# A change to a kernel

A Trainium2 kernel in Tile. Each change is traced through the code before it is run; then its result is given, and at the end why.

## The inputs

From the reference program:

~~~python
kernel_name = 'mk_xattn_ffn_d2_seqx_r4_43a457'
~~~

The reference program's inputs, by name, type and shape:

~~~text
x: float32 [16, 256, 256]
ctx_1024: float32 [16, 256, 256]
L0_xattn_igate_w: float32 [8, 768]
L0_xattn_igate_b: float32 [8]
L0_xattn_fgate_w: float32 [8, 768]
L0_xattn_fgate_b: float32 [8]
L0_xattn_ln_scale: float32 [256]
L0_ffn_gate_w: float32 [16, 256]
L0_ffn_Wg: float32 [16, 512, 256]
L0_ffn_Wu: float32 [16, 512, 256]
L0_ffn_Wd: float32 [16, 256, 512]
L0_ffn_Ws_g: float32 [512, 256]
L0_ffn_Ws_u: float32 [512, 256]
L0_ffn_Ws_d: float32 [256, 512]
L1_ffn_Wg: float32 [256, 8]
L1_ffn_bg: float32 [8]
L1_ffn_W1: float32 [8, 256, 1024]
L1_ffn_b1: float32 [8, 1024]
L1_ffn_W2: float32 [8, 1024, 256]
L1_ffn_b2: float32 [8, 256]
L1_ffn_gamma: float32 [256]
L1_ffn_beta: float32 [256]
~~~

## The kernel

This version passes the check below. Parts that the changes do not touch are left out, as marked.

~~~python
from contextlib import ExitStack
import concourse.bass as bass
import concourse.tile as tile
from concourse import mybir
from concourse.masks import make_identity
from concourse._compat import with_exitstack
# ... lines 7 to 12 stand in the diff
AX = mybir.AxisListType
PSUM = bass.MemoryType.PSUM
P = 128
B, S, D = 16, 256, 256
HB = B // 2
NT = B * S // P
NH, DH = 8, 32
E0, F0, CAP = 16, 512, 32
E1, H1 = 8, 1024
LN_EPS = 1e-5
CELL_EPS = 1e-6
BIG = 1e30
TT = 256
NJ = B * S * 2 // TT + E1 - 1
NU = B * S * 2 // TT + E1 // 2
NE = -((E1 * (TT - 1) - B * S) // TT)
RS = B * S
XROWS = E1 * RS + E1 * TT
INIT = 512
# ... lines 32 to 36 left out
PK = PK_B2 + D
LOWEST = -3e38
ENGINES = {getattr(mybir.EngineType, e) for e in ("PE", "Activation", "DVE", "SP")}
@with_exitstack
def xattn_ffn_kernel(ctx: ExitStack, tc: tile.TileContext, ins, out: bass.AP):
    nc = tc.nc
    x_d, ctx_d, ctxT_d = ins["x"], ins["ctx"], ins["ctxT"]
    const = ctx.enter_context(tc.tile_pool(name="const", bufs=1))
    stat = ctx.enter_context(tc.tile_pool(name="stat", bufs=2))
    xs = const.tile([P, NT, D], F32, name="xs")
# ... lines 47 to 49 left out
    ident = const.tile([P, P], F32, name="ident")
    make_identity(nc, ident)
    causal = const.tile([P, 3, P], F32, name="causal")
    nc.vector.memset(causal, 1.0)
    for k in (0, 2):
        nc.gpsimd.affine_select(
# ... lines 56 to 65 stand in the diff
                   allow_small_or_imprecise_dtypes=True)
    before_m = const.tile([P, P], F32, name="before_m")
    nc.vector.memset(before_m, 1.0)
    nc.gpsimd.affine_select(
        out=before_m, in_=before_m, pattern=[[1, P]], base=-1, channel_multiplier=-1,
        compare_op=ALU.is_ge, fill=0.0,
    )
    ones_m = const.tile([P, P], F32, name="ones_m")
    nc.vector.memset(ones_m, 1.0)
    idf = const.tile([P, NT], F32, name="idf")
    nc.gpsimd.iota(idf, pattern=[[P, NT]], base=0, channel_multiplier=1,
                   allow_small_or_imprecise_dtypes=True)
    dram = ctx.enter_context(tc.tile_pool(name="dram", bufs=1, space=DRAM))
# ... lines 79 to 96 left out
    def blank_rows(n, behind=None):
        for _ in range(n):
            store = next(blanks, None)
            if store is not None and behind is not None:
                tc.add_manual_dep(
                    store.ins, behind.ins.name,
                    mybir.DependencyInfo(mybir.DependencyClass.NoSync,
                                         mybir.DependencyReason.DATA),
                    reason="not before the loads of this batch",
                )
# ... lines 107 to 113 left out
    base = const.tile([P, 2], F32, name="base")
# ... lines 115 to 122 left out
    wg = const.tile([P, 2, E1], F32, name="wg1")
    bg = const.tile([P, E1], F32, name="bg1")
    nc.sync.dma_start(wg, ins["Wg1"].rearrange("(c p) e -> p c e", p=P))
    nc.sync.dma_start(bg, ins["bg"].partition_broadcast(P))
    gam = const.tile([P, D], F32, name="gam")
# ... lines 128 to 133 stand in the diff
        ve = stat.tile([P, n], F32, tag="rv_ve", name=f"{name}_ve", padded_shape=[P, NT])
        nc.vector.tensor_scalar(ve, var, eps, None, ALU.add)
        hi = stat.tile([P, n], I32, tag="rv_hi", name=f"{name}_hi", padded_shape=[P, NT])
        nc.vector.tensor_scalar(hi, ve.bitcast(I32), 1, None, ALU.logical_shift_right)
        if pool is None:
            r = stat.tile([P, n], F32, tag="rv_r", name=f"{name}_r", padded_shape=[P, NT])
        else:
            r = pool.tile([P, n], F32, tag=f"rv_{name[:2]}", name=f"{name}_r", bufs=4,
                          padded_shape=[P, 8])
        nc.vector.tensor_scalar(r.bitcast(I32), hi, -1.0, float(0x5F3759DF), ALU.mult, ALU.add)
        t = stat.tile([P, n], F32, tag="rv_t", name=f"{name}_t", padded_shape=[P, NT])
        for _ in range(3):
            nc.vector.scalar_tensor_tensor(t, r, -0.5, r, ALU.mult, ALU.mult)
            nc.vector.tensor_tensor(t, t, ve, ALU.mult)
            nc.vector.scalar_tensor_tensor(r, t, 1.5, r, ALU.add, ALU.mult)
        return r
    def stats(mv, i, src):
        st = stat.tile([P, 6], F32, tag="bnst", name="bnst", bufs=6)
        nc.vector.bn_stats(st, src)
        nc.vector.bn_aggr(mv[:, i, :], st)
    def new_mv(name):
        return stat.tile([P, NT, 2], F32, tag="mv", name=name)
# ... lines 156 to 178 stand in the diff
        nc.vector.memset(cneg, 0.0)
        nc.gpsimd.affine_select(
            out=cneg, in_=cneg, pattern=[[1, P]], base=0, channel_multiplier=-1,
            compare_op=ALU.is_ge, fill=-BIG,
# ... lines 183 to 185 left out
        nc.gpsimd.affine_select(
            out=bmk, in_=bmk, pattern=[[-DH, 4], [0, DH]], base=0, channel_multiplier=1,
            compare_op=ALU.is_ge, fill=0.0,
        )
        nc.gpsimd.affine_select(
# ... lines 191 to 222 stand in the diff
                    stats(mv1, i, xs[:, 8 * k + i, :])
                r1 = rsqrt_v(mv1[:, :, 1], 8, f"r1_{k}")
                nr1 = gp.tile([P, 8], F32, tag="nr1", name=f"nr1_{k}", bufs=2)
                nc.vector.scalar_tensor_tensor(nr1, mv1[:, :, 0], -1.0, r1, ALU.mult, ALU.mult)
                for b in range(4 * k, 4 * k + 4):
# ... lines 228 to 230 left out
                    nc.scalar.activation(q[:, 1, :], xs[:, 2 * b + 1, :], AF.Identity,
                                         bias=nr1[:, i + 1 : i + 2], scale=r1[:, i + 1 : i + 2])
                    pt = ps_t.tile([P, 2, S], F32, tag="pt", name=f"pt_{b}")
                    for c in range(2):
                        for th in range(2):
                            nc.tensor.transpose(
# ... lines 237 to 252 stand in the diff
            nc.scalar.activation(gs.rearrange("p b s -> p (b s)"),
                                 gps.rearrange("p k c -> p (k c)"), AF.Identity, bias=gb)
            g_d = dram.tile([2, P, S], F32, name="g_d")
            for j in range(4):
# ... lines 257 to 264 left out
            nc.sync.dma_start(ig, g_d[0])
            ef = gp.tile([P, S], F32, name="ef")
            nc.vector.scalar_tensor_tensor(ef, fg, -1.0, fg, ALU.mult, ALU.min)
            nc.scalar.activation(ef, ef, AF.Exp)
# ... lines 269 to 274 stand in the diff
            nc.vector.tensor_tensor(aa, ig, cs, ALU.subtract)
            Mx = gp.tile([P, S], F32, name="Mx")
# ... lines 277 to 299 stand in the diff
            for th in range(2):
                nc.tensor.transpose(pw[:, 1, th * P : (th + 1) * P], nm[:, th * P : (th + 1) * P],
                                    ident)
# ... lines 303 to 349 stand in the diff
                    bmk.rearrange("p j e -> p (j e)").unsqueeze(1).to_broadcast([P, 2, P]),
                    ALU.mult, ALU.mult,
                )
                zc = zcs[b % 2]
                for c in range(2):
                    nc.vector.scalar_tensor_tensor(
# ... lines 356 to 402 stand in the diff
                        if th:
                            for j in range(4):
                                rows = slice(DH * j, DH * (j + 1))
                                nc.tensor.matmul(hT[rows, c, cols], bd[:, c, rows], qg[:, c, :],
                                                 start=True, stop=False)
                        for j in range(4):
                            rows = slice(DH * j, DH * (j + 1))
                            nc.tensor.matmul(
                                hT[rows, c, cols],
# ... lines 412 to 421 stand in the diff
                        if i < 4:
                            lhs, rhs = sel[:, i, :], ct[:, j, i, :]
# ... lines 424 to 513 stand in the diff
    hid = work.enter_context(tc.tile_pool(name="e_hid", bufs=2, reuse_waits="tile"))
# ... lines 515 to 537 stand in the diff
        for f in fns:
            m, f = f if isinstance(f, tuple) else (1, f)
            after(n, f, *args)
# ... lines 541 to 543 left out
        for fn, args in later.pop(now[0], []):
# ... lines 545 to 554 left out
    nc.sync.dma_start(wsg, ins["Ws_gT"].rearrange("(c p) f -> p c f", p=P))
    nc.sync.dma_start(wsu, ins["Ws_uT"].rearrange("(c p) f -> p c f", p=P))
    nc.sync.dma_start(wsd, ins["Ws_dT"].rearrange("(c p) d -> p c d", p=P))
# ... lines 558 to 585 stand in the diff
                nc.tensor.transpose(pt[:, k, :], h2[:, k, c * P : (c + 1) * P], ident)
            if c == 0:
                nc.scalar.copy(h2T_of(g)[:, c], pt)
            else:
                nc.vector.tensor_copy(h2T_of(g)[:, c], pt)
    def logits(g):
        if g % 4 == 0:
            lgs[g // 4] = ps_t.tile([P, 512], F32, tag="pt", name=f"lg_{g // 4}")
# ... lines 594 to 606 left out
        pl = ps_a.tile([P, 2, 2, 4, 32], F32, tag="pa", name=f"lt_{hb}")
# ... lines 608 to 640 left out
            ps = ps_a.tile([P, 2, P], F32, tag="pa", name=f"scT_{hb}", padded_shape=[P, 4, P])
# ... lines 642 to 658 left out
        for k, src in enumerate((ix, ch["w"])):
# ... lines 660 to 671 left out
        at = tp.tile([P, 2, E0], F32, tag="at", name=f"at_{hb}", bufs=1)
# ... lines 673 to 680 left out
        four = slice(4 * g, 4 * g + 4)
# ... lines 682 to 731 left out
        pt = ps_t.tile([P, 2, 2, P], F32, tag="pt", name=f"xt_{k}")
# ... lines 733 to 791 left out
    def fetch_1(p, at):
# ... lines 793 to 797 left out
        for b in (2 * p, 2 * p + 1):
            kT = cp.tile([P, 2, S], F32, tag="kT", name=f"kT_{b}", bufs=2)
            nc.sync.dma_start(kT, ctxT_d[b].rearrange("(c p) s -> p c s", p=P))
            at["kT"].append(kT)
    def stats_of(p, at, name):
        at["mv"] = mv = tp.tile([P, 4, 2], F32, tag=name, name=f"{name}_{p}")
        for k in range(4):
            stats(mv, k, xs[:, 4 * p + k, :])
# ... lines 806 to 812 stand in the diff
            nc.scalar.activation(outs[k], xs[:, 4 * p + k, :], AF.Identity,
                                 bias=nr[:, k : k + 1], scale=r[:, k : k + 1])
    def attend_3(p, at):
# ... lines 816 to 820 left out
            kk = ps_a.tile([P, 4, P], F32, tag="pa", name=f"kk_{b}")
# ... lines 822 to 831 left out
    def attend_4(p, at):
        for m in range(2):
            sm, q = at["sm"][m], at["q"][m]
            pp = ps_a.tile([P, 2, D], F32, tag="pa", name=f"pp_{2 * p + m}")
# ... lines 836 to 838 left out
            nc.vector.tensor_tensor(q, q, pp, ALU.add)
            two = slice(4 * p + 2 * m, 4 * p + 2 * m + 2)
            nc.vector.tensor_tensor(xs[:, two, :], xs[:, two, :], q, ALU.add)
# ... lines 842 to 848 stand in the diff
        normalized(p, at, [sts[k // 2][:, k % 2, 0, 0:D] for k in range(4)])
        for m in range(2):
            two = slice(4 * p + 2 * m, 4 * p + 2 * m + 2)
            in_turn(nc.gpsimd.tensor_copy(sts[m][:, :, :, D + 1],
                                          idf[:, two].unsqueeze(2).to_broadcast([P, 2, 2])))
# ... lines 854 to 856 left out
    def attend_8(p, at):
        sts = at["st"]
# ... lines 859 to 861 left out
            pt = ps_a.tile([P, 2, 2, P], F32, tag="pa", name=f"nt_{b}")
# ... lines 863 to 870 left out
        four = slice(4 * p, 4 * p + 4)
        nc.sync.dma_start(res_v[:, four, :], xs[:, four, :])
    def attend_9(p, at):
        lps = ps_a.tile([P, 4, E1], F32, tag="pa", name=f"lps_{p}", padded_shape=[P, 64, E1])
# ... lines 875 to 890 left out
        nc.scalar.activation(df, df, AF.Tanh, scale=0.5)
# ... lines 892 to 905 left out
                nc.vector.tensor_scalar(at["st"][m][:, :, k, D], df[:, 2 * m : 2 * m + 2], sign,
                                        1.0, ALU.mult, ALU.add)
    def attend_11(p, at):
        nonlocal run
        oh, ms, sts = at["oh"], at["ms"], at["st"]
        rk = ps_a.tile([P, 5, E1], F32, tag="pa", name=f"rk_{p}", padded_shape=[P, 64, E1])
# ... lines 912 to 956 left out
    def table(half):
# ... lines 958 to 968 left out
        tiles = tp.tile([P, E1], F32, name=f"tiles{half}", bufs=1)
        nc.vector.tensor_reduce(tiles, cmp, AX.X, ALU.add)
        step = tiles
        if not whole:
            nc.vector.tensor_tensor(tiles, tiles, done[:, 0:E1], ALU.subtract)
            step = tp.tile([P, E1], F32, name="step", bufs=1)
# ... lines 975 to 981 stand in the diff
                         padded_shape=[P, NJ - NE, E1])
        nc.vector.tensor_tensor(
            behind, upto.unsqueeze(1).to_broadcast([P, n, E1]),
            iota_s[:, 0:n].unsqueeze(2).to_broadcast([P, n, E1]), ALU.is_le,
# ... lines 986 to 1038 left out
        load = nc.sync.dma_start(x, xg_d[bass.ds(r, TT), :].rearrange("(h p) c -> p h c", p=P))
# ... lines 1040 to 1047 left out
        wb = wp.tile([P, PK - PK_B1], F32, tag="wb", name=f"wb_{j}", bufs=4)
        wts[k] = w1, w2, wb
        rows = bass.ds(e * P, P)
# ... lines 1051 to 1060 left out
        (w, _, wb), xT = wts[k], xTs.pop(k)
# ... lines 1062 to 1076 left out
        (_, w, wb), x = wts.pop(k), xs_of.pop(j)
# ... lines 1078 to 1103 left out
        group = group_of(j)
        at, j, n = ats[j], group[0], len(group)
        old = j < NE
        number, other = at[:, 0 : 2 * n, 0], at[:, 0 : 2 * n, 1]
        def new(name, shape=(), dt=F32):
# ... lines 1109 to 1111 left out
        step = new("step", (2 * E1,))
# ... lines 1113 to 1129 left out
        row, num, fin = (new(name, (), U32) for name in ("row", "num", "fin"))
# ... lines 1131 to 1140 left out
            sums_of[j] = sg.tile([P, 2, 2, D], F32, tag="st", name=f"sums_{j}")
        for c, src in enumerate((y_d, res_d)):
# ... lines 1143 to 1163 left out
        sums = sums_of[j]
# ... lines 1165 to 1171 left out
        sums, mv, r = sums_of.pop(j), mvs.pop(j), r5s.pop(j)
# ... lines 1173 to 1186 left out
        group = group_of(j)
# ... lines 1188 to 1219 left out
    def fetch(k, how):
        if k >= len(jobs):
            return
        if jobs[k][0] and jobs[k][1] >= known[0]:
            due.append((k, how))
        else:
            how[jobs[k][0]](k, *jobs[k][1:])
# ... lines 1227 to 1241 left out
    def job(k):
        nonlocal pending
        kind, args = jobs[k][0], jobs[k][1:]
# ... lines 1245 to 1252 left out
            fetch_w(k + 2)
        end_job()
        if k + 1 < 2 * E0:
            fetch_d(k + 1, *jobs[k + 1][1:])
# ... lines 1257 to 1270 stand in the diff
        if g < 3:
            after(3, enter_1, g + 5)
        after(4, logits, g + 4)
        shared(g)
# ... lines 1275 to 1293 left out
    more = nc.values_load(
        total[0:1, 0:1], min_val=0, max_val=NJ - NE,
        skip_runtime_bounds_check_because="the sum of at most NJ - NE tiles",
    )
# ... lines 1298 to 1341 left out
    feed, ins = {}, {}
# ... lines 1343 to 1345 left out
        ins[name] = nc.dram_tensor(f"in_{name}", v.shape, mybir.dt.from_np(v.dtype),
                                   kind="ExternalInput").ap()
# ... lines 1348 to 1352 left out
~~~

## The check

Each version is built for the chip and then run in the instruction-level simulator with its race detector on. The run must end, and the outputs must be finite and agree with the reference within bounds. A version can fail by a data race, a semaphore race, a deadlock, NaN or inf, wrong values, a read of memory that it has not written, or a refusal by the build. The simulator fills memory that was never written with NaN and refuses most reads of bytes that still belong to an earlier tile. Tile gives a tile its slot at its first write; tiles of one tag take their slots in the order in which the code first writes them, while other ready work may be reordered; a deadlock over slots is found when the kernel is built.

## Change 1, to the kernel above

~~~diff
--- before.py
+++ after.py
@@ -7,6 +7,7 @@
 F32 = mybir.dt.float32
 U32 = mybir.dt.uint32
 I32 = mybir.dt.int32
+BF16 = mybir.dt.bfloat16
 DRAM = bass.MemoryType.DRAM
 AF = mybir.ActivationFunctionType
 ALU = mybir.AluOpType
@@ -56,10 +57,8 @@
             out=causal[:, k, :], in_=causal[:, k, :], pattern=[[1, P]], base=0,
             channel_multiplier=-1, compare_op=ALU.is_ge, fill=0.0,
         )
-    ones = const.tile([P, S], F32, name="ones")
-    nc.vector.memset(ones, 1.0)
-    iota_s = const.tile([P, S], F32, name="iota_s")
-    nc.gpsimd.iota(iota_s, pattern=[[1, S]], base=0, channel_multiplier=0,
+    iota_s = const.tile([P, 64], F32, name="iota_s")
+    nc.gpsimd.iota(iota_s, pattern=[[1, 64]], base=0, channel_multiplier=0,
                    allow_small_or_imprecise_dtypes=True)
     iota_p = const.tile([P, 2], F32, name="iota_p")
     nc.gpsimd.iota(iota_p, pattern=[[P, 2]], base=0, channel_multiplier=1,
@@ -128,6 +127,8 @@
     bet = const.tile([P, D], F32, name="bet")
     nc.sync.dma_start(gam, ins["gamma"].partition_broadcast(P))
     nc.sync.dma_start(bet, ins["beta"].partition_broadcast(P))
+    lnsc = const.tile([P, D], F32, name="lnsc")
+    nc.sync.dma_start(lnsc, ins["ln_scale"].partition_broadcast(P))
     start = const.tile([P, E1], F32, name="start")
     nc.vector.tensor_scalar(start, iota_s[:, 0:E1], float(RS), None, ALU.mult)
     def rsqrt_v(var, n, name, pool=None, eps=LN_EPS):
@@ -156,23 +157,97 @@
     def normalize(dst, src, mv, r, i):
         nc.vector.tensor_scalar(dst, src, mv[:, i, 0:1], r[:, i : i + 1], ALU.subtract, ALU.mult)
     mv2 = new_mv("mv2")
+    keep = ctx.enter_context(tc.tile_pool(name="keep", bufs=1, reuse_waits="tile"))
+    sg = ctx.enter_context(tc.tile_pool(name="t_stage", bufs=6, reuse_waits="tile"))
+    h2_d = [dram.tile([HB * S, D], F32, name=f"h2_d{k}") for k in range(2)]
+    r2s, h2s, hhs = {}, {}, {}
+    front = []
+    def in_turn(*group):
+        for i in group:
+            for before in front:
+                tc.add_manual_dep(
+                    i.ins, before.ins.name,
+                    mybir.DependencyInfo(mybir.DependencyClass.NoSync,
+                                         mybir.DependencyReason.DATA),
+                    reason="the written order",
+                )
+        front[:] = group
+    def scaled(mv, name, pool):
+        n = mv.shape[1]
+        r = rsqrt_v(mv[:, :, 1], n, name, pool)
+        nr = pool.tile([P, n], F32, tag=f"n{name[:2]}", name=f"n{name}", bufs=4)
+        nc.vector.scalar_tensor_tensor(nr, mv[:, :, 0], -1.0, r, ALU.mult, ALU.mult)
+        return r, nr
+    def enter_0(k):
+        r2s[k] = scaled(mv2[:, 8 * k : 8 * k + 8, :], f"r2_{k}", keep)
+    def enter_1(g):
+        r, nr = r2s[g // 2]
+        h2s[g] = h2 = sg.tile([P, 4, D], F32, tag="st", name=f"h2_{g}")
+        for k in range(4):
+            i = 4 * g + k
+            nc.scalar.activation(h2[:, k, :], xs[:, i, :], AF.Identity,
+                                 bias=nr[:, i % 8 : i % 8 + 1], scale=r[:, i % 8 : i % 8 + 1])
+    def store_h2(g):
+        nc.sync.dma_start(
+            h2_d[g // 4][(g % 4) * 512 : (g % 4 + 1) * 512, :]
+            .rearrange("(k p) d -> p k d", p=P), h2s[g],
+        )
+    def scale_of(g):
+        hh, mvh = hhs[g]
+        hhs[g] = (hh, *scaled(mvh, f"rh_{g}", keep))
+    def layernorm(g, k):
+        hh, rh, nrh = hhs[g]
+        h = hh[k // 4][:, k % 4, :]
+        nc.scalar.activation(h, h, AF.Identity,
+                             bias=nrh[:, k : k + 1], scale=rh[:, k : k + 1])
+    def add_h(g, m):
+        h = hhs[g][0][m // 2][:, 2 * (m % 2) : 2 * (m % 2) + 2, :]
+        tok = slice(8 * g + 2 * m, 8 * g + 2 * m + 2)
+        in_turn(nc.gpsimd.tensor_tensor(
+            h, h, lnsc.unsqueeze(1).to_broadcast([P, 2, D]),
+            ALU.mult,
+        ))
+        in_turn(nc.gpsimd.tensor_tensor(xs[:, tok, :], xs[:, tok, :], h, ALU.add))
+    def stats_x(g, m):
+        for i in (8 * g + 2 * m, 8 * g + 2 * m + 1):
+            stats(mv2, i, xs[:, i, :])
+    extra = {}
+    def plan(i, place, fn, *args):
+        extra.setdefault((i, place), []).append((fn, args))
+    def extras(i, place):
+        for fn, args in extra.pop((i, place), []):
+            fn(*args)
+    for g in range(4):
+        i = 4 * g + 5
+        plan(i, 3, scale_of, g)
+        for m in range(4):
+            n = i + 1 + m // 2
+            for k in (2 * m, 2 * m + 1):
+                plan(n, 0 if k % 4 < 2 else k % 4 - 1, layernorm, g, k)
+            plan(n, 0 if m % 2 == 0 else 2, add_h, g, m)
+            plan(n + 1, 1 if m % 2 == 0 else 3, stats_x, g, m)
+        plan(i + (4 if g < 3 else 3), 3, enter_0, g)
+        if g < 2:
+            for k in range(2):
+                plan(i + 6 + k, 3, enter_1, 2 * g + k)
+                plan(i + 7 + k, 0, store_h2, 2 * g + k)
     with ExitStack() as ph:
         wide = ph.enter_context(tc.tile_pool(name="a_wide", bufs=1))
-        qT = wide.tile([P, 2, B, S], F32, name="qT")
-        ctxT = wide.tile([P, 2, B, S], F32, name="ctxT")
+        qTs = [wide.tile([P, 2, HB, S], F32, name="qT_0")]
+        La = wide.tile([P, B, 2, P], BF16, name="La")
+        Rm = [wide.tile([P, 2, 4, P], BF16, name=f"Rm_{th}") for th in range(2)]
+        qTs.append(wide.tile([P, 2, HB, S], F32, name="qT_1"))
+        def qT(b, n=1):
+            return qTs[b // HB][:, :, b % HB : b % HB + n, :]
         gw = wide.tile([P, 6, 2 * NH], F32, name="gw")
         gw4 = wide.tile([P, 4, 32], F32, name="gw4")
         gb = wide.tile([P, 1], F32, name="gb")
-        lnsc = wide.tile([P, D], F32, name="lnsc")
         nc.vector.memset(gb, 0.0)
         nc.vector.memset(gw4, 0.0)
         nc.sync.dma_start(gw, ins["gates_wT"].rearrange("(c p) g -> p c g", p=P))
         for j in range(4):
             nc.sync.dma_start(gb[32 * j : 32 * j + 2 * NH, :],
                               ins["gates_b"].rearrange("(g o) -> g o", o=1))
-        nc.sync.dma_start(lnsc, ins["ln_scale"].partition_broadcast(P))
-        for b in range(B):
-            nc.sync.dma_start(ctxT[:, :, b, :], ctxT_d[b].rearrange("(c p) s -> p c s", p=P))
         nc.vector.tensor_copy(gw4[:, 0:2, 0 : 2 * NH], gw[:, 0:2, :])
         nc.vector.tensor_tensor(gw4[:, 2:4, 0 : 2 * NH], gw[:, 2:4, :], gw[:, 4:6, :], ALU.add)
         cneg = wide.tile([P, P], F32, name="cneg")
@@ -191,32 +266,40 @@
             out=bmk, in_=bmk, pattern=[[DH, 4], [0, DH]], base=DH - 1, channel_multiplier=-1,
             compare_op=ALU.is_ge, fill=0.0,
         )
-        La = wide.tile([P, B, P], F32, name="La")
-        Rm = wide.tile([P, 4, P], F32, name="Rm")
-        nc.vector.memset(La, 1.0)
-        nc.vector.memset(Rm, 1.0)
-        for u in range(4):
-            rows = slice(32 * u, 32 * u + 32)
-            nc.gpsimd.affine_select(
-                out=La[rows], in_=La[rows], pattern=[[-1, B], [0, P]], base=-4,
-                channel_multiplier=1, compare_op=ALU.is_equal, fill=0.0,
-            )
-            nc.gpsimd.affine_select(
-                out=Rm[rows], in_=Rm[rows], pattern=[[-1, 4], [0, P]], base=0,
-                channel_multiplier=1, compare_op=ALU.is_equal, fill=0.0,
-            )
+        strips = ident.rearrange("p (h r) -> p h r", h=2)
+        ind2 = wide.tile([P, 2, B], F32, name="ind2")
+        ind = wide.tile([P, B], F32, name="ind")
+        nc.vector.tensor_reduce(ind2, strips[:, :, 12:60].rearrange("p h (i b) -> p h b i", i=3),
+                                AX.X, ALU.add)
+        nc.vector.tensor_tensor(ind, ind2[:, 0, :], ind2[:, 1, :], ALU.add)
+        nc.gpsimd.tensor_copy(La.rearrange("p b c t -> p b (c t)"),
+                              ind.unsqueeze(2).to_broadcast([P, B, 2 * P]))
+        jind = wide.tile([P, 2, 4], F32, name="jind")
+        nc.vector.tensor_reduce(jind, strips[:, :, 0:12].rearrange("p h (i j) -> p h j i", i=3),
+                                AX.X, ALU.add)
+        for th in range(2):
+            for c in range(2):
+                nc.gpsimd.tensor_copy(Rm[th][:, c],
+                                      jind[:, th, :].unsqueeze(2).to_broadcast([P, 4, P]))
+        idb = wide.tile([P, P], BF16, name="idb")
+        nc.vector.tensor_copy(idb, ident)
+        cn4 = wide.tile([P, 4, P], BF16, name="cn4")
+        nc.vector.tensor_copy(cn4, cneg.unsqueeze(1).to_broadcast([P, 4, P]))
         w1T = wide.tile([P, P], F32, name="w1T")
         nmT = wide.tile([P, 2, P], F32, name="nmT")
         sel = wide.tile([P, 4, 32], F32, name="sel")
         nc.vector.memset(sel, 0.0)
         for i in range(4):
             nc.vector.memset(sel[:, i, i : i + 1], 1.0)
-        gq = wide.tile([P, P], F32, name="gq")
+        gq_d = dram.tile([P, P], F32, name="gq_d")
         with ExitStack() as pg:
             gp = pg.enter_context(tc.tile_pool(name="g_sb", bufs=1))
             qp = pg.enter_context(tc.tile_pool(name="g_q", bufs=3))
             ps_t = pg.enter_context(tc.tile_pool(name="g_pst", bufs=3, space=PSUM))
             ps_g = pg.enter_context(tc.tile_pool(name="g_psg", bufs=1, space=PSUM))
+            ctxT = gp.tile([P, 2, B, S], F32, name="ctxT")
+            for b in range(B):
+                nc.sync.dma_start(ctxT[:, :, b, :], ctxT_d[b].rearrange("(c p) s -> p c s", p=P))
             for k in range(4):
                 mv1 = gp.tile([P, 8, 2], F32, tag="mv1", name=f"mv1_{k}", bufs=2)
                 for i in range(8):
@@ -237,16 +320,16 @@
                                 pt[:, c, th * P : (th + 1) * P], q[:, th, c * P : (c + 1) * P],
                                 ident,
                             )
-                    nc.scalar.copy(qT[:, :, b, :], pt)
+                    nc.scalar.copy(qT(b)[:, :, 0, :], pt)
             gps = ps_g.tile([P, 2, 512], F32, name="gps")
             for n in range(4):
-                src = (qT, ctxT)[n // 2]
                 for hf in range(2):
                     for j in range(4):
                         b = 4 * j + 2 * hf
                         nc.tensor.matmul(
                             gps[32 * j : 32 * j + 32, hf, :], gw4[:, n, :],
-                            src[:, n % 2, b : b + 2, :].rearrange("p b s -> p (b s)"),
+                            (ctxT[:, n % 2, b : b + 2, :] if n > 1 else qT(b, 2)[:, n])
+                            .rearrange("p b s -> p (b s)"),
                             start=(n == 0), stop=(n == 3),
                         )
             gs = gp.tile([P, 4, S], F32, name="gs")
@@ -269,6 +352,8 @@
             nc.scalar.activation(ef, ef, AF.Ln, bias=1.0)
             lf = gp.tile([P, S], F32, name="lf")
             nc.vector.scalar_tensor_tensor(lf, fg, 0.0, ef, ALU.min, ALU.subtract)
+            ones = gp.tile([P, S], F32, name="ones")
+            nc.vector.memset(ones, 1.0)
             cs = gp.tile([P, S], F32, name="cs")
             nc.vector.tensor_tensor_scan(cs, ones, lf, 0.0, ALU.mult, ALU.add)
             aa = gp.tile([P, S], F32, name="aa")
@@ -277,23 +362,34 @@
             nc.vector.tensor_tensor_scan(Mx, aa, aa, LOWEST, ALU.max, ALU.max)
             nM = gp.tile([P, S], F32, name="nM")
             nc.vector.tensor_scalar(nM, Mx, -1.0, None, ALU.mult)
-            a_d = dram.tile([2, P, S], F32, name="a_d")
-            nc.sync.dma_start(a_d[0], aa)
-            nc.sync.dma_start(a_d[1], nM)
-            for u in range(4):
-                nc.sync.dma_start(
-                    La[32 * u : 32 * u + 4, :, :],
-                    a_d[0].rearrange("(b c j) (h t) -> c h j b t", c=2, j=4, h=2)[u // 2, u % 2],
-                )
-                nc.sync.dma_start(
-                    Rm[32 * u + 4 : 32 * u + 4 + B, :, :],
-                    a_d[1].rearrange("(b c j) (h t) -> c h b j t", c=2, j=4, h=2)[u // 2, u % 2],
-                )
+            a_d = dram.tile([2, P, 3, S], BF16, name="a_d")
+            for k, v in enumerate((aa, nM)):
+                v3 = gp.tile([P, 3, S], BF16, name=f"v3_{k}")
+                rest = gp.tile([P, S], F32, name=f"rest_{k}")
+                nc.vector.tensor_copy(v3[:, 0, :], v)
+                nc.vector.tensor_tensor(rest, v, v3[:, 0, :], ALU.subtract)
+                nc.vector.tensor_copy(v3[:, 1, :], rest)
+                nc.vector.tensor_tensor(v3[:, 2, :], rest, v3[:, 1, :], ALU.subtract)
+                nc.sync.dma_start(a_d[k], v3)
+            for th in range(2):
+                for i in range(3):
+                    row = 64 * th + 4 * i
+                    nc.sync.dma_start(
+                        La[row : row + 4].rearrange("p b c t -> p (b c) t"),
+                        a_d[0].rearrange("(bc j) i (h t) -> h i j bc t", j=4, h=2)[th, i],
+                    )
+                    row = 64 * th + 12 + B * i
+                    nc.sync.dma_start(
+                        Rm[th][row : row + B].rearrange("p c j t -> p (c j) t"),
+                        a_d[1].rearrange("(b cj) i (h t) -> h i b cj t", cj=8, h=2)[th, i],
+                    )
             nm = gp.tile([P, S], F32, name="nm")
             nc.vector.tensor_tensor(nm, cs, Mx, ALU.add)
             w1 = gp.tile([P, P], F32, name="w1")
             nc.scalar.activation(w1, aa[:, 0:P], AF.Exp, bias=nM[:, P - 1 : P])
+            gq = gp.tile([P, P], F32, name="gq")
             nc.scalar.activation(gq, Mx[:, P:S], AF.Exp, bias=Mx[:, P - 1 : P], scale=-1.0)
+            nc.sync.dma_start(gq_d, gq)
             nc.scalar.activation(nm, nm, AF.Exp, scale=-1.0)
             pw = ps_t.tile([P, 2, S], F32, tag="pt", name="pw1")
             nc.tensor.transpose(pw[:, 0, 0:P], w1, ident)
@@ -303,47 +399,64 @@
             nc.vector.tensor_copy(w1T, pw[:, 0, 0:P])
             nc.vector.tensor_copy(nmT.rearrange("p t c -> p (t c)"), pw[:, 1, :])
         with ExitStack() as pa:
-            dp = pa.enter_context(tc.tile_pool(name="at_d", bufs=2))
-            cp = pa.enter_context(tc.tile_pool(name="at_c", bufs=3))
-            sp = pa.enter_context(tc.tile_pool(name="at_s", bufs=2))
-            hp = pa.enter_context(tc.tile_pool(name="at_h", bufs=3))
-            np_ = pa.enter_context(tc.tile_pool(name="at_n", bufs=2))
-            ps_a = pa.enter_context(tc.tile_pool(name="at_psa", bufs=2, space=PSUM))
-            ps_q = pa.enter_context(tc.tile_pool(name="at_psq", bufs=2, space=PSUM))
-            ps_m = pa.enter_context(tc.tile_pool(name="at_psm", bufs=2, space=PSUM))
-            dts, cts, qks, hts, nss, cks, sts = {}, {}, {}, {}, {}, {}, {}
+            pa.enter_context(tc.manual_schedule(engines=ENGINES))
+            dp = pa.enter_context(tc.tile_pool(name="at_d", bufs=3, reuse_waits="tile"))
+            cp = pa.enter_context(tc.tile_pool(name="at_c", bufs=4, reuse_waits="tile"))
+            sp = pa.enter_context(tc.tile_pool(name="at_s", bufs=2, reuse_waits="tile"))
+            np_ = pa.enter_context(tc.tile_pool(name="at_n", bufs=2, reuse_waits="tile"))
+            ps_r = pa.enter_context(tc.tile_pool(name="at_psr", bufs=1, space=PSUM))
+            ps_q = pa.enter_context(tc.tile_pool(name="at_psq", bufs=1, space=PSUM))
+            ps_h = pa.enter_context(tc.tile_pool(name="at_psh", bufs=1, space=PSUM))
+            ps_s = pa.enter_context(tc.tile_pool(name="at_pss", bufs=1, space=PSUM))
+            ps_f = pa.enter_context(tc.tile_pool(name="at_psf", bufs=1, space=PSUM))
+            kts, cks, qgs, vs, dts, sts, hts, nss, pds, qks = ({} for _ in range(10))
             zcs = [wide.tile([P, 2, 4, 32], F32, name=f"zc_{k}") for k in range(2)]
             for zc in zcs:
                 nc.gpsimd.memset(zc, 0.0)
             def fetch(b):
-                ck = cp.tile([P, 2, D], F32, tag="ck", name=f"ck_{b}")
-                load = nc.sync.dma_start(ck, ctx_d[b].rearrange("(t p) d -> p t d", p=P))
-                cks[b] = ck
-                if b > 1:
-                    blank_rows(4, load)
-            def state(b):
+                cks[b] = ck = cp.tile([P, 2, D], F32, tag="ck", name=f"ck_{b}")
+                nc.sync.dma_start(ck, ctx_d[b].rearrange("(t p) d -> p t d", p=P))
+                qgs[b] = gb_ = cp.tile([P, 2, P], F32, tag="gb", name=f"gb_{b}", bufs=3)
+                four = gq_d[b * NH : (b + 1) * NH, :].rearrange("(c j) s -> j c s", c=2)
+                for j in range(4):
+                    nc.sync.dma_start(gb_[DH * j : DH * (j + 1)],
+                                      four[j].unsqueeze(0).to_broadcast([DH, 2, P]))
+                kts[b] = kt = cp.tile([P, 2, S], F32, tag="kt", name=f"kt_{b}", bufs=3)
+                nc.sync.dma_start(kt, ctxT_d[b].rearrange("(c p) s -> p c s", p=P))
+            def prepare(b):
                 ck, pairs = cks[b], slice(b * NH, (b + 1) * NH)
-                v1 = sp.tile([P, 2, P + 4], F32, tag="v1", name=f"v1_{b}")
+                vs[b] = v1 = sp.tile([P, 2, P + 4], F32, tag="v1", name=f"v1_{b}")
                 wb = w1T[:, pairs].rearrange("p (c j) -> p c j", c=2)
                 for c in range(2):
-                    nc.gpsimd.tensor_tensor(
+                    in_turn(nc.gpsimd.tensor_tensor(
                         v1[:, c, 0:P].rearrange("p (j e) -> p j e", e=DH),
                         ck[:, 0, c * P : (c + 1) * P].rearrange("p (j e) -> p j e", e=DH),
                         wb[:, c, :].unsqueeze(2).to_broadcast([P, 4, DH]), ALU.mult,
-                    )
-                nc.gpsimd.tensor_copy(v1[:, :, P : P + 4], wb)
-                st = ps_m.tile([P, 2, 256], F32, tag="m", name=f"st_{b}")
+                    ))
+                in_turn(nc.gpsimd.tensor_copy(v1[:, :, P : P + 4], wb))
+                qg = qgs[b]
+                in_turn(nc.gpsimd.tensor_tensor(qg, qT(b)[:, :, 0, P:S], qg, ALU.mult))
+            def decay(b, u):
+                if u == 0:
+                    dts[b] = dp.tile([P, 4, 4, P], F32, tag="dt", name=f"dt_{b}")
+                ar = ps_r.tile([P, 4, P], F32, tag="ar", name=f"ar_{b}_{u}")
+                arr = ar.rearrange("p j s -> p (j s)")
+                nc.tensor.matmul(arr, idb, cn4.rearrange("p j s -> p (j s)"), start=True,
+                                 stop=False)
+                nc.tensor.matmul(arr, La[:, b, u // 2, :],
+                                 Rm[u % 2][:, u // 2].rearrange("p j s -> p (j s)"),
+                                 start=False, stop=True)
+                nc.scalar.activation(dts[b][:, :, u], ar, AF.Exp)
+            def state(b):
+                bank = ps_s.tile([P, 512], F32, tag="s", name=f"st_{b}")
+                nss[b - 1] = bank[:, 3 * P : 4 * P]
+                if b == B:
+                    return
+                st = bank[:, 0 : 2 * P + 8].rearrange("p (c e) -> p c e", c=2)
+                ck, v1 = cks[b], vs.pop(b)
                 for c in range(2):
-                    nc.tensor.matmul(st[:, c, 0 : P + 4], ck[:, 0, c * P : (c + 1) * P],
-                                     v1[:, c, :], start=True, stop=True)
-                gbc = ps_m.tile([P, 2, 256], F32, tag="m", name=f"gbc_{b}")
-                for c in range(2):
-                    for j in range(4):
-                        h = b * NH + 4 * c + j
-                        nc.tensor.matmul(
-                            gbc[DH * j : DH * (j + 1), c, 0:P],
-                            ident[:, h : h + 1].to_broadcast([P, DH]), gq, start=True, stop=True,
-                        )
+                    nc.tensor.matmul(st[:, c, :], ck[:, 0, c * P : (c + 1) * P], v1[:, c, :],
+                                     start=True, stop=True)
                 bd = sp.tile([P, 2, P], F32, tag="bd", name=f"bd_{b}")
                 nc.vector.scalar_tensor_tensor(
                     bd, st[:, :, 0:P], DH ** -0.5,
@@ -356,47 +469,26 @@
                         zc[:, c, :, 2 * c + 1], st[:, c, P : P + 4], DH ** -0.5, bmk[:, :, 0],
                         ALU.mult, ALU.mult,
                     )
-                qg = sp.tile([P, 2, P], F32, tag="qg", name=f"qg_{b}")
-                nc.vector.tensor_tensor(qg, qT[:, :, b, P:S], gbc[:, :, 0:P], ALU.mult)
-                sts[b] = bd, zc, qg
-            def decay(b, u):
-                if u == 0:
-                    dts[b] = dp.tile([P, 4, 4, P], F32, tag="dt", name=f"dt_{b}")
-                rows = slice(32 * u, 32 * u + 4 + B)
-                ar = ps_a.tile([P, 4, P], F32, tag="ar", name=f"ar_{b}_{u}")
-                nc.tensor.matmul(ar.rearrange("p j s -> p (j s)"), La[rows, b, :],
-                                 Rm[rows].rearrange("p j s -> p (j s)"), start=True, stop=True)
-                nc.vector.tensor_tensor(
-                    dts[b][:, :, u, :], ar, cneg.unsqueeze(1).to_broadcast([P, 4, P]), ALU.min
+                sts[b] = bd, zc
+            def scores(b, c):
+                if c == 0:
+                    qks[b] = ps_q.tile([P, 4, 4, P], F32, tag="qk", name=f"qk_{b}")
+                qk, kt = (qks[b], kts[b]) if c == 0 else (qks.pop(b), kts.pop(b))
+                for th in range(2):
+                    cols = slice(th * P, (th + 1) * P)
+                    for j in range(4):
+                        rows = slice(DH * j, DH * (j + 1))
+                        nc.tensor.matmul(qk[:, j, 2 * c + th, :], kt[rows, c, cols],
+                                         qT(b)[rows, c, 0, cols], start=True, stop=True)
+                two = slice(2 * c, 2 * c + 2)
+                ct = dts[b][:, :, two].rearrange("p j u s -> p j (u s)")
+                nc.vector.scalar_tensor_tensor(
+                    ct, qk[:, :, two].rearrange("p j u s -> p j (u s)"), DH ** -0.5, ct,
+                    ALU.mult, ALU.mult,
                 )
-                if u == 3:
-                    for p in range(2):
-                        nc.scalar.activation(dts[b][:, 2 * p : 2 * p + 2],
-                                             dts[b][:, 2 * p : 2 * p + 2], AF.Exp)
-            def scores(b):
-                for p in range(2):
-                    qk = ps_q.tile([P, 2, 4, P], F32, tag="qk", name=f"qk_{b}_{p}")
-                    for u in range(4):
-                        c, cols = u // 2, slice((u % 2) * P, (u % 2 + 1) * P)
-                        for j in range(2):
-                            rows = slice(DH * (2 * p + j), DH * (2 * p + j + 1))
-                            nc.tensor.matmul(qk[:, j, u, :], ctxT[rows, c, b, cols],
-                                             qT[rows, c, b, cols], start=True, stop=True)
-                    qks[b, p] = qk
-            def weigh(b):
-                ct = dp.tile([P, 4, 4, P], F32, tag="ct", name=f"ct_{b}")
-                for p in range(2):
-                    two = slice(2 * p, 2 * p + 2)
-                    nc.vector.scalar_tensor_tensor(
-                        ct[:, two].rearrange("p j u s -> p (j u s)"),
-                        qks.pop((b, p)).rearrange("p j u s -> p (j u s)"), DH ** -0.5,
-                        dts[b][:, two].rearrange("p j u s -> p (j u s)"), ALU.mult, ALU.mult,
-                    )
-                cts[b] = ct
             def values(b):
-                ct, ck = cts.pop(b), cks.pop(b)
-                bd, zc, qg = sts.pop(b)
-                hT = ps_m.tile([P, 2, S], F32, tag="m", name=f"hT_{b}")
+                ct, ck, bd, qg = dts[b], cks.pop(b), sts[b][0], qgs[b]
+                hT = ps_h.tile([P, 2, S], F32, tag="h", name=f"hT_{b}")
                 for c in range(2):
                     for th in range(2):
                         cols = slice(th * P, (th + 1) * P)
@@ -412,10 +504,10 @@
                                 ck[:, th, c * P + DH * j : c * P + DH * (j + 1)],
                                 ct[:, j, 2 * c + th, :], start=(th == 0), stop=True,
                             )
-                hs = hp.tile([P, 2, S], F32, tag="hs", name=f"hs_{b}")
+                hts[b] = hs = sp.tile([P, 2, S], F32, tag="hs", name=f"hs_{b}")
                 nc.scalar.copy(hs, hT)
-                hts[b] = hs
-                ns = ps_m.tile([P, P], F32, tag="m", name=f"ns_{b}", padded_shape=[P, 512])
+            def sums(b):
+                ct, zc, qg, ns = dts.pop(b), sts.pop(b)[1], qgs.pop(b), nss.pop(b)
                 for i in range(6):
                     for j in range(4):
                         rows = slice(DH * j, DH * (j + 1))
@@ -424,90 +516,75 @@
                         else:
                             lhs, rhs = zc[:, i - 4, j, :], qg[:, i - 4, :]
                         nc.tensor.matmul(ns[rows, :], lhs, rhs, start=(i == 0), stop=(i == 5))
-                nb = hp.tile([P, P], F32, tag="nb", name=f"nb_{b}")
+                nss[b] = nb = sp.tile([P, P], F32, tag="nb", name=f"nb_{b}")
                 nc.scalar.copy(nb, ns)
-                nss[b] = nb
-            hhs = {}
-            def finish(b):
-                g = b // 4
-                pt = ps_m.tile([P, 2, 2, P], F32, tag="m", name=f"ht_{b}")
+            def turn_back(b):
+                pd = ps_h.tile([P, 4, 32], F32, tag="h", name=f"pd_{b}", padded_shape=[P, 16, 32])
+                nc.tensor.transpose(pd.rearrange("p j i -> p (j i)"), nss.pop(b), ident)
+                pt = ps_f.tile([P, 2, 2, P], F32, tag="f", name=f"ht_{b}")
+                hs = hts.pop(b)
                 for th in range(2):
                     for c in range(2):
-                        nc.tensor.transpose(pt[:, th, c, :], hts[b][:, c, th * P : (th + 1) * P],
+                        nc.tensor.transpose(pt[:, th, c, :], hs[:, c, th * P : (th + 1) * P],
                                             ident)
-                pd = ps_m.tile([P, 4, 32], F32, tag="m", name=f"pd_{b}", padded_shape=[P, 16, 32])
-                nc.tensor.transpose(pd.rearrange("p j i -> p (j i)"), nss.pop(b), ident)
-                sums = pd[:, :, 0:4].rearrange("p j (c t) -> p t c j", c=2)
+                part = pd[:, :, 0:4].rearrange("p j (c t) -> p t c j", c=2)
                 nmb = nmT[:, :, b * NH : (b + 1) * NH].rearrange("p t (c j) -> p t c j", c=2)
                 den = np_.tile([P, 2, 2, 4], F32, tag="den", name=f"den_{b}")
                 for th in range(2):
-                    nc.vector.tensor_tensor(den[:, th], sums[:, th], nmb[:, th], ALU.max)
-                    nc.vector.scalar_tensor_tensor(den[:, th], sums[:, th], -1.0, den[:, th],
+                    nc.vector.tensor_tensor(den[:, th], part[:, th], nmb[:, th], ALU.max)
+                    nc.vector.scalar_tensor_tensor(den[:, th], part[:, th], -1.0, den[:, th],
                                                    ALU.mult, ALU.max)
                 nc.vector.tensor_scalar(den, den, CELL_EPS, None, ALU.add)
                 nc.vector.reciprocal(den, den)
-                if b % 4 == 0:
-                    hhs[g] = (np_.tile([P, 8, D], F32, tag="hh", name=f"hh_{g}"),
-                              np_.tile([P, 8, 2], F32, tag="mvh", name=f"mvh_{g}"))
-                hh, mvh = hhs[g]
-                i = 2 * (b % 4)
+                pds[b] = pt, den
+            def divide(b):
+                g, i = b // 4, 2 * (b % 4)
+                if i == 0:
+                    hhs[g] = ([sg.tile([P, 4, D], F32, tag="st", name=f"hh_{g}_{k}")
+                               for k in range(2)],
+                              keep.tile([P, 8, 2], F32, tag="mvh", name=f"mvh_{g}", bufs=2))
+                hh, mvh = hhs[g][0][i // 4], hhs[g][1]
+                pt, den = pds.pop(b)
                 nc.vector.tensor_tensor(
-                    hh[:, i : i + 2, :].rearrange("p t (h e) -> p t h e", e=DH),
+                    hh[:, i % 4 : i % 4 + 2, :].rearrange("p t (h e) -> p t h e", e=DH),
                     pt.rearrange("p t c (j e) -> p t (c j) e", e=DH),
                     den.rearrange("p t c j -> p t (c j)").unsqueeze(3).to_broadcast([P, 2, NH, DH]),
                     ALU.mult,
                 )
                 for k in (i, i + 1):
-                    stats(mvh, k, hh[:, k, :])
-                if b % 4 < 3:
-                    return
-                rh = rsqrt_v(mvh[:, :, 1], 8, f"rh_{g}")
-                nrh = np_.tile([P, 8], F32, tag="nrh", name=f"nrh_{g}")
-                nc.vector.scalar_tensor_tensor(nrh, mvh[:, :, 0], -1.0, rh, ALU.mult, ALU.mult)
-                for bb in range(4):
-                    two = slice(2 * bb, 2 * bb + 2)
-                    tok = slice(8 * g + 2 * bb, 8 * g + 2 * bb + 2)
-                    for k in (2 * bb, 2 * bb + 1):
-                        nc.scalar.activation(hh[:, k, :], hh[:, k, :], AF.Identity,
-                                             bias=nrh[:, k : k + 1], scale=rh[:, k : k + 1])
-                    nc.gpsimd.tensor_tensor(
-                        hh[:, two, :], hh[:, two, :], lnsc.unsqueeze(1).to_broadcast([P, 2, D]),
-                        ALU.mult,
-                    )
-                    nc.gpsimd.tensor_tensor(xs[:, tok, :], xs[:, tok, :], hh[:, two, :], ALU.add)
-                    for k in (0, 1):
-                        i = 8 * g + 2 * bb + k
-                        stats(mv2, i, xs[:, i, :])
+                    stats(mvh, k, hh[:, k % 4, :])
+            def step(i):
+                def at(b, fn, *args):
+                    if 0 <= b < B:
+                        fn(b, *args)
+                at(i + 4, fetch)
+                if i > 0:
+                    blank_rows(4)
+                at(i + 2, prepare)
+                at(i + 2, decay, 0)
+                if 0 <= i + 1 <= B:
+                    state(i + 1)
+                at(i + 2, decay, 1)
+                at(i, values)
+                extras(i, 0)
+                at(i + 2, decay, 2)
+                at(i + 1, scores, 0)
+                extras(i, 1)
+                at(i - 1, turn_back)
+                at(i + 2, decay, 3)
+                extras(i, 2)
+                at(i + 1, scores, 1)
+                at(i, sums)
+                at(i - 1, divide)
+                extras(i, 3)
             fetch(0)
             fetch(1)
-            state(0)
-            for u in range(4):
-                decay(0, u)
-            scores(0)
-            for b in range(B):
-                more = b + 1 < B
-                if b + 2 < B:
-                    fetch(b + 2)
-                if more:
-                    decay(b + 1, 0)
-                    decay(b + 1, 1)
-                weigh(b)
-                if more:
-                    scores(b + 1)
-                    decay(b + 1, 2)
-                    decay(b + 1, 3)
-                values(b)
-                if more:
-                    state(b + 1)
-                if b >= 1:
-                    finish(b - 1)
-            finish(B - 1)
-    h2_d = [dram.tile([HB * S, D], F32, name=f"h2_d{k}") for k in range(2)]
+            for i in range(-2, B + 1):
+                step(i)
     x2_d = [dram.tile([HB * S, D], F32, name=f"x2_d{k}") for k in range(2)]
     res_v = res_d[0 : B * S, :].rearrange("(n p) d -> p n d", p=P)
     work = ctx.enter_context(ExitStack())
     work.enter_context(tc.manual_schedule(engines=ENGINES))
-    keep = work.enter_context(tc.tile_pool(name="keep", bufs=1, reuse_waits="tile"))
     big = work.enter_context(tc.tile_pool(name="big", bufs=7, reuse_waits="tile"))
     wp = work.enter_context(tc.tile_pool(name="e_w", bufs=2, reuse_waits="tile"))
     xp = work.enter_context(tc.tile_pool(name="e_x", bufs=5, reuse_waits="tile"))
@@ -515,23 +592,11 @@
     cp = work.enter_context(tc.tile_pool(name="l_ctx", bufs=3, reuse_waits="tile"))
     qp = work.enter_context(tc.tile_pool(name="l_q", bufs=4, reuse_waits="tile"))
     tp = work.enter_context(tc.tile_pool(name="t_tmp", bufs=2, reuse_waits="tile"))
-    sg = work.enter_context(tc.tile_pool(name="t_stage", bufs=6, reuse_waits="tile"))
+    ps_a = work.enter_context(tc.tile_pool(name="psa", bufs=2, space=PSUM, reuse_waits="tile"))
+    ps_m = work.enter_context(tc.tile_pool(name="psm", bufs=3, space=PSUM, reuse_waits="tile"))
     ps_t = work.enter_context(tc.tile_pool(name="pst", bufs=1, space=PSUM, reuse_waits="tile"))
-    ps_m = work.enter_context(tc.tile_pool(name="psm", bufs=3, space=PSUM, reuse_waits="tile"))
     ps_o = work.enter_context(tc.tile_pool(name="pso", bufs=2, space=PSUM, reuse_waits="tile"))
-    ps_a = work.enter_context(tc.tile_pool(name="psa", bufs=2, space=PSUM, reuse_waits="tile"))
     now, later = [0], {}
-    front = []
-    def in_turn(*group):
-        for i in group:
-            for before in front:
-                tc.add_manual_dep(
-                    i.ins, before.ins.name,
-                    mybir.DependencyInfo(mybir.DependencyClass.NoSync,
-                                         mybir.DependencyReason.DATA),
-                    reason="the written order",
-                )
-        front[:] = group
     def after(n, fn, *args):
         later.setdefault(now[0] + n, []).append((fn, args))
     def steps(n, fns, *args):
@@ -558,28 +623,11 @@
     h2Ts += [new_h2T(2), new_h2T(3)]
     def h2T_of(g):
         return h2Ts[g // 2][:, g % 2]
-    def scaled(mv, name, pool=None):
-        n = mv.shape[1]
-        r = rsqrt_v(mv[:, :, 1], n, name, pool or tp)
-        nr = (pool or tp).tile([P, n], F32, tag=f"n{name[:2]}", name=f"n{name}", bufs=4)
-        nc.vector.scalar_tensor_tensor(nr, mv[:, :, 0], -1.0, r, ALU.mult, ALU.mult)
-        return r, nr
-    r2s, h2s, lgs = {}, {}, {}
-    def enter_1(g):
-        if g % 2 == 0:
-            r2s[g // 2] = scaled(mv2[:, 4 * g : 4 * g + 8, :], f"r2_{g // 2}", keep)
-        r, nr = r2s[g // 2]
-        h2s[g] = h2 = sg.tile([P, 4, D], F32, tag="st", name=f"h2_{g}")
-        for k in range(4):
-            i = 4 * g + k
-            nc.scalar.activation(h2[:, k, :], xs[:, i, :], AF.Identity,
-                                 bias=nr[:, i % 8 : i % 8 + 1], scale=r[:, i % 8 : i % 8 + 1])
+    lgs = {}
     def enter_2(g):
+        if g >= 4:
+            store_h2(g)
         h2 = h2s.pop(g)
-        nc.sync.dma_start(
-            h2_d[g // 4][(g % 4) * 512 : (g % 4 + 1) * 512, :]
-            .rearrange("(k p) d -> p k d", p=P), h2,
-        )
         for c in range(2):
             pt = ps_a.tile([P, 4, P], F32, tag="pa", name=f"h2t_{g}_{c}")
             for k in range(4):
@@ -806,7 +854,7 @@
     def attend_1(p, at):
         stats_of(p, at, "mv3")
     def attend_2(p, at):
-        at["r"] = scaled(at["mv"], f"r3_{p}")
+        at["r"] = scaled(at["mv"], f"r3_{p}", tp)
     def normalized(p, at, outs):
         r, nr = at["r"]
         for k in range(4):
@@ -842,7 +890,7 @@
     def attend_5(p, at):
         stats_of(p, at, "mv4")
     def attend_6(p, at):
-        at["r"] = scaled(at["mv"], f"r4_{p}")
+        at["r"] = scaled(at["mv"], f"r4_{p}", tp)
     def attend_7(p, at):
         at["st"] = sts = [sg.tile([P, 2, 2, XW], F32, tag="st", name=f"st_{2 * p + m}")
                           for m in range(2)]
@@ -975,7 +1023,7 @@
             nc.vector.tensor_tensor(step, tiles, done[:, 0:E1], ALU.add)
             nc.vector.tensor_tensor(step, step, done[:, 1 : E1 + 1], ALU.subtract)
         upto = tp.tile([P, E1], F32, name=f"upto{half}", bufs=1)
-        nc.vector.tensor_tensor_scan(upto, ones[:, 0:E1], tiles, 0.0, ALU.mult, ALU.add)
+        nc.vector.tensor_tensor_scan(upto, ones_m[:, 0:E1], tiles, 0.0, ALU.mult, ALU.add)
         if not whole:
             nc.vector.tensor_copy(total, upto[:, E1 - 1 : E1])
         behind = tp.tile([P, n, E1], F32, tag="behind", name=f"behind{half}", bufs=1,
@@ -1257,14 +1305,13 @@
         if k + 2 >= 2 * E0:
             fetch_w(k + 2)
         pending = k, ht
-    enter_1(0)
-    enter_1(1)
     for g in range(4):
         enter_2(g)
-        if g < 3:
-            enter_1(g + 2)
         if g:
             logits(g - 1)
+        for place in range(4):
+            extras(B + 1 + g, place)
+    enter_1(4)
     after(1, logits, 3)
     for g in range(4):
         after(2, enter_2, g + 4)
~~~

### Trace

**1. The diff, hunk by hunk.**
- The `BF16` name is added.
- Const tile `ones` [P,256] goes; `iota_s` narrows to 64 columns; `lnsc` moves from `wide` to `const`.
- Pools `keep` and `sg` and the tiles `h2_d` move ahead of the attention phase. `in_turn`, `scaled` and `enter_1` move ahead as well, and new helpers are `enter_0`, `store_h2`, `scale_of`, `layernorm`, `add_h`, `stats_x`, `plan`, `extras`.
- `qT` splits into two halves. `La` [P,16,2,128] and two `Rm` [P,2,4,128] become bf16. `ctxT` moves to `gp`, `gq` goes through `gq_d`, and `idb`, `cn4` are new.
- `a_d` holds three bf16 pieces per value.
- Attention gets a manual schedule and five PSUM pools of one buffer; the loop becomes `step(i)`, i = -2..16.
- Work phase: PSUM pool order, `scaled` with `tp`, `ones_m` in the scan, and a tail loop that runs `extras(17..20)`.

**2. `ones` and `iota_s`.** The printed late reader takes `iota_s[:, 0:n]`. NJ = 32+7 = 39 and NE = 9, so n is at most 39, under 64. `start` takes 8 columns. The scan now reads `ones_m[:, 0:E1]`, which a memset fills. The gate scan's `ones` is set in `gp` before `cs`. Other readers of `iota_s` in left-out lines cannot be examined.

**3. Does `ar` still equal a minus M?** `strips` is `ident` seen as h=2 times 64. `ind` is 1 at row 64h+12+16i+b, column b. `jind[:, th]` is 1 at row 64th+4i+j, column j, and zero in the other half.
The DMAs put `aa` pieces in `La` rows 64th+4i..+3, and `nM` pieces in `Rm[th]` rows 64th+12+16i..+15. For th=1, i=2 that is rows 108..123, inside the half.
The source index is 8b+4c+j. "(bc j)" with j=4 gives bc=2b+c, matching `p (b c) t`; "(b cj)" with cj=8 matches `p (c j) t`. The product for (b,u) with c=u//2, th=u%2 is the sum of pieces of a[b,c,j] at key t plus the sum of nM pieces at query t. The other half of `Rm[th]` is zero against finite `La`.
Every row of both is written by the Pool copies before the DMAs overwrite some. Rows 60..63 are zero.

**4. Precision and mask.** Three bf16 pieces of a 24-bit value, each residual taken in fp32, lose next to nothing. PSUM accumulates in fp32. The mask comes from `idb` times `cn4`, about -1e30 where query is before key, else 0; bf16 has that range. Exp gives 0 there. The old `min` with 0 only clipped rounding above zero, since a is at most M on kept entries. The first matmul has `start=True` and covers the 512 columns, the second adds. Each output is one bank, as the Trainium skill's PSUM page demands. No infinity arises.

**5. Banks.** `ar` 1, `qk` 4·4·128 = 2048 fp32 = 4, `h` 1, `s` 1, `f` 1: eight in all. The g pools are closed first. `qk[:, j]` lies one bank per j and row tile j writes only bank j, so different row tiles never meet in a bank; the skill's PSUM page names that as the dangerous pair.

**6. The shared bank `s`.** `st` takes columns 0..263, `ns` takes 384..511. Could an `ns` start spoil `st`? `start` clears bits and not data, and both `st` groups are closed by then. Within `ns`, j picks the quadrant, so each quadrant has one open group over i=0..5. `state(i+1)` sets `nss[i]`, `sums(i)` uses it in the same step. At i=15, `state(16)` returns before any `st` write, and `sums(15)` makes the first write. At i=-1, `nss[-1]` is never used. The next bank's first write follows the `nb` copy.

**7. Loop trips.** i=-2: `fetch(2)`, `prepare(0)`, decay(0). i=-1: `state(0)`, `scores(0)`. i=0: `values(0)`, `sums(0)`. i=1: `turn_back(0)`, `divide(0)`. i=16: `turn_back(15)`, `divide(15)`. Each reads what an earlier step, or an earlier call of the same step, wrote.

**8. Can the SP queue close a cycle over slots?** `gb_{b+3}` is fetched at step b-1 but `gb_b` is last read by `sums(b)` at step b, so SP stalls there. What does PE need up to `sums(b)`? `kt_{b+1}` (fetched at step b-3), `ck_b`, `ck_{b+1}`, `gb_b`, and v1_{b+1} from `prepare(b+1)`; all their loads stand earlier on SP. `kt_{b+3}` waits for `scores(b,1)` in step b-1, `ck_{b+4}` for `values(b)`; neither needs a later load. `store_h2` only drains. Pool's `prepare(b+2)` at step b needs `gb_{b+2}`, which waits for `sums(b-1)`, earlier. No cycle.
The `dt` ring of three: step b-2 to step b, next written at b+1. `v1`, `bd`, `hs`, `nb` with two are also clear. `hT_b` is copied out before `pd_{b-1}` takes the `h` slot, and `pd` is read by `den` before `hT_{b+1}`.

**9. The `st` ring of six in `sg`.** First writes: hh00 step 1, hh01 3, hh10 5, hh11 7, hh20 9, hh21 11, h2_0 (11,3), h2_1 (12,3), hh30 13, hh31 15, h2_2 (15,3), h2_3 (16,3). Last uses: hh00 step 6, hh01 7, hh10 10, hh11 11, hh20 14, hh21 (15,2). The seventh to twelfth each find the one six before finished. h2_4 comes after `enter_2(0)` has read h2_0.

**10. The plan.** g=0: `scale_of` (5,3) follows `divide(3)` at step 4. `layernorm` precedes `add_h` in the same place or an earlier one. `stats_x` for m=3 is at (8,3), `enter_0(0)` at (9,3), `enter_1(0)` at (11,3). For g=3, i=17: `stats_x(3,3)` and `enter_0(3)` both fall at (20,3) in that appended order, and the tail loop reaches 20. `enter_0(2)` at (17,3) precedes `enter_1(4)`. `store_h2(3)` at (17,0) comes before `enter_2(3)` pops h2_3. Groups 4..7 are stored in `enter_2`.

**11. Operands and names.** The new Pool operations read and write SBUF only. `hhs[g]` is a pair until `scale_of`, then a triple, and each reader unpacks the right form. Ten dicts meet ten names. `four[j]` is gate row 8b+4c+j broadcast to 32 partitions, the old `gbc` layout. `gw` matmuls read `qT(b,2)` with b even, so a pair never crosses the half. A DRAM tile orders `gq_d` and `a_d` stores before their loads; the skill's DMA page requires the completion wait, which the tile tracking supplies.

**12. Space.** Attention adds `sg` (about 25 KiB) and `dt` 24 KiB, but `ctxT` (32 KiB) left `wide` and `La` and `Rm` together are only 12 KiB. Attention's total stays well below the limit.

**13. Weighing.** Nothing traced fails. The riskiest access is the early `gb` refill on SP against the late read in `sums`; its order is closed by every load PE needs standing earlier in that queue, with `at(i + 4, fetch)` running four steps ahead. Residual doubt lies in left-out readers of `iota_s` and in pools now opened outside the manual schedule. The forecast is a pass.

Verdict before the run: it passes the check (chance of passing: 80 in 100).

### Result

The version passed the check.

## Why change 1 passed

A near version failed with a data race:

~~~text
PsumBankConflict: PSUM bank conflict (core 0): PE WRITE(qk_0_0_767) and the earlier PE WRITE(qk_0_0_767) both use PSUM bank 1, partitions 0-31, and nothing orders them: the earlier instruction is PE instruction #130 and engine PE is only synchronized with PE instructions through #125. PSUM collision: two Tensor Engine matmuls from different row tiles (stationary operands at SBUF partitions 0 and 32, tiling mode 32x128) write the same PSUM bank quadrant (partitions 0-127 and 0-127) without ordering. The PE array runs different row tiles of one tiling mode concurrently; on trn2 this is NRT error 1004 (PSUM_COLLISION) at 4 or more fp32 columns per matmul and silently wrong sums at 1-2 columns.
[cut]
~~~

From that version to this one (the hunks that bear on the fault; 3 others are left out):

~~~diff
--- before.py
+++ after.py
@@ -406,9 +406,9 @@
             np_ = pa.enter_context(tc.tile_pool(name="at_n", bufs=2, reuse_waits="tile"))
             ps_r = pa.enter_context(tc.tile_pool(name="at_psr", bufs=1, space=PSUM))
-            ps_q = pa.enter_context(tc.tile_pool(name="at_psq", bufs=2, space=PSUM))
+            ps_q = pa.enter_context(tc.tile_pool(name="at_psq", bufs=1, space=PSUM))
             ps_h = pa.enter_context(tc.tile_pool(name="at_psh", bufs=1, space=PSUM))
             ps_s = pa.enter_context(tc.tile_pool(name="at_pss", bufs=1, space=PSUM))
             ps_f = pa.enter_context(tc.tile_pool(name="at_psf", bufs=1, space=PSUM))
-            kts, cks, qgs, vs, dts, sts, hts, nss, pds = ({} for _ in range(9))
+            kts, cks, qgs, vs, dts, sts, hts, nss, pds, qks = ({} for _ in range(10))
             zcs = [wide.tile([P, 2, 4, 32], F32, name=f"zc_{k}") for k in range(2)]
             for zc in zcs:
@@ -472,15 +472,19 @@
                 sts[b] = bd, zc
             def scores(b, c):
-                qk = ps_q.tile([P, 2, 4, P], F32, tag="qk", name=f"qk_{b}_{c}")
-                kt = kts[b] if c == 0 else kts.pop(b)
+                if c == 0:
+                    qks[b] = ps_q.tile([P, 4, 4, P], F32, tag="qk", name=f"qk_{b}")
+                qk, kt = (qks[b], kts[b]) if c == 0 else (qks.pop(b), kts.pop(b))
                 for th in range(2):
                     cols = slice(th * P, (th + 1) * P)
                     for j in range(4):
                         rows = slice(DH * j, DH * (j + 1))
-                        nc.tensor.matmul(qk[:, th, j, :], kt[rows, c, cols],
+                        nc.tensor.matmul(qk[:, j, 2 * c + th, :], kt[rows, c, cols],
                                          qT(b)[rows, c, 0, cols], start=True, stop=True)
-                ct = dts[b][:, 2 * c : 2 * c + 2].rearrange("p u j s -> p (u j s)")
-                nc.vector.scalar_tensor_tensor(ct, qk.rearrange("p u j s -> p (u j s)"),
-                                               DH ** -0.5, ct, ALU.mult, ALU.mult)
+                two = slice(2 * c, 2 * c + 2)
+                ct = dts[b][:, :, two].rearrange("p j u s -> p j (u s)")
+                nc.vector.scalar_tensor_tensor(
+                    ct, qk[:, :, two].rearrange("p j u s -> p j (u s)"), DH ** -0.5, ct,
+                    ALU.mult, ALU.mult,
+                )
             def values(b):
                 ct, ck, bd, qg = dts[b], cks.pop(b), sts[b][0], qgs[b]
~~~

The easiest place to break is `scores`. Each `j` takes its stationary operand from `kt[rows, c, cols]` with `rows = slice(DH * j, DH * (j + 1))`, so j = 0..3 are four row tiles. The rule, from the message and the Trainium skill's PSUM page, is that matmuls from different row tiles of one tiling mode may not write one bank quadrant without order.

The near version wrote `qk[:, th, j, :]` in a `[P, 2, 4, P]` tile. Four j blocks of 512 bytes fill one 2 KiB bank, so all four row tiles shared it. Its run stopped on two writes of `qk_0_0`, in one bank, from operands at partitions 0 and 32.

The passing version writes `qk[:, j, 2 * c + th, :]` in `[P, 4, 4, P]`: the bank is picked by j alone, and every matmul in it comes from one row tile. The tile takes four banks, so `bufs=1` keeps the four that two tiles of two banks used.

The layout adds one meeting: the c = 0 read on VectorE covers half of every bank, which the c = 1 matmuls then write. Columns are disjoint, but the bank is the same; Tile's bank-level tracking orders the two engines. The run reported no conflict.

On a chip. No chip run of this version is shown, and a pass in the simulator leaves that open.

The trace in hindsight. The forecast was right. Step 5 decided it: `qk` is 4·4·128 = 2048 fp32, four banks, one per j, and the pools sum to 4+1+1+1+1 = 8. That is the line the near version lacked. One step is false in a detail: step 12 counts `dt` 24 KiB as added, but the old `dp` pool already held `dt` and `ct`, two buffers each of 8 KiB, 32 KiB in all, so `dp` shrinks by 8 KiB. The conclusion that space suffices is not hurt. Recounted with the same values: the `st` ring of twelve first writes in step 9, rows 108..123 in step 3, and the fetch distances in step 8.

Step 5 left one meeting unexamined: the c = 0 read against c = 1 writes in the same banks. Step 13 ranked the `gb` refill above the bank layout.

Step 12's total and step 2's unseen readers of `iota_s` rested on left-out lines; the pass settles both for this build, as it does the doubt about pools opened outside the manual schedule.

To carry over. When a change regroups matmuls whose stationary operands start at different 32-partition rows, compute the bank of each output from its free-dimension index and check that no bank quadrant takes two row tiles of one tiling mode without order. If one tile is then evacuated in parts, also check what orders each read against the later writes to those banks.
